# Denominator reduction moved from the Vector engine to the Scalar engine's accumulator output, with new semaphore counts

A Trainium2 kernel in raw Bass, reviewed for correctness before it was run.

## The reference

~~~python
import numpy as np
import jax
import jax.numpy as jnp
def _softmax(x, axis=-1):
    return jax.nn.softmax(x, axis=axis)
def _gelu(x):
    return jax.nn.gelu(x, approximate=True)
def _silu(x):
    return jax.nn.silu(x)
def _sigmoid(x):
    return jax.nn.sigmoid(x)
def _layernorm(x, axis=-1, eps=1e-05):
    m = jnp.mean(x, axis=axis, keepdims=True)
    v = jnp.var(x, axis=axis, keepdims=True)
    return (x - m) / jnp.sqrt(v + eps)
def _scatter_add(tgt, idx, src, axis=0):
    return tgt.at[idx].add(src)
def _segment_sum(src, seg, n):
    return jax.ops.segment_sum(src, seg, n)
kernel_name = 'mk_rec_standalone_d1_rec_r8_37c588'
def setup_inputs(seed: int=0):
    np.random.seed(seed)
    _w = jnp.asarray
    def _rec_inputs():
        import jax
        import jax.numpy as jnp
        _rk = jax.random.key(seed)
        r_behavior_embs = -0.000161372 + 0.999968 * jax.random.normal(jax.random.fold_in(_rk, 1), (2048, 200, 64), jnp.float32)
        r_pratical_seq_len = jax.random.randint(jax.random.fold_in(_rk, 2), (2048,), 1, 201, jnp.int32)
        return (r_behavior_embs, r_pratical_seq_len)
    r_behavior_embs, r_pratical_seq_len = _rec_inputs()
    def _L0_rec_setup():
        import jax, jax.numpy as jnp
        import numpy as np
        N, L, D, A, K = (1024, 200, 64, 5, 4)
        key = jax.random.key(seed)
        k1, k2, k3, k4, k5, k6 = jax.random.split(key, 6)
        return {'behavior_embs': jax.random.normal(k1, (N, L, D), dtype=jnp.float32), 'pratical_seq_len': jax.random.randint(k2, (N,), 1, L + 1), 'W1_w': jax.random.normal(k3, (A, D), dtype=jnp.float32) * (1.0 / np.sqrt(D)), 'W1_b': jax.random.normal(k4, (A,), dtype=jnp.float32) * 0.01, 'W2_w': jax.random.normal(k5, (K, A), dtype=jnp.float32) * (1.0 / np.sqrt(A)), 'W2_b': jax.random.normal(k6, (K,), dtype=jnp.float32) * 0.01}
    _L0_rec_all = _L0_rec_setup()
    _L0_rec_in = {k: v for k, v in _L0_rec_all.items() if k in ('W1_w', 'W1_b', 'W2_w', 'W2_b')}
    del _L0_rec_all
    return {'r_behavior_embs': r_behavior_embs, 'r_pratical_seq_len': r_pratical_seq_len, 'L0_rec_W1_w': _L0_rec_in['W1_w'], 'L0_rec_W1_b': _L0_rec_in['W1_b'], 'L0_rec_W2_w': _L0_rec_in['W2_w'], 'L0_rec_W2_b': _L0_rec_in['W2_b']}
def reference(r_behavior_embs, r_pratical_seq_len, L0_rec_W1_w, L0_rec_W1_b, L0_rec_W2_w, L0_rec_W2_b):
    import jax
    import jax.numpy as jnp
    def _L0_rec_ref(behavior_embs, pratical_seq_len, W1_w, W1_b, W2_w, W2_b):
        import jax, jax.numpy as jnp
        import numpy as np
        N, L, D, A, K = (1024, 200, 64, 5, 4)
        n, l, d = behavior_embs.shape
        valid = jnp.arange(l) < pratical_seq_len[:, None]
        h = behavior_embs
        s = jnp.tanh(jnp.einsum('nld,ad->nla', h, W1_w) + W1_b)
        s = jnp.einsum('nla,ka->nlk', s, W2_w) + W2_b
        s = jnp.where(valid[:, :, None], s, -jnp.inf)
        s = jnp.swapaxes(s, -1, -2)
        e = jnp.exp(s - jnp.max(s))
        denom = jnp.sum(e, axis=-1, keepdims=True)
        p = e / jnp.where(denom == 0, 1.0, denom)
        return jnp.einsum('nkl,nld->nkd', p, h)
    y = _L0_rec_ref(r_behavior_embs, r_pratical_seq_len, L0_rec_W1_w, L0_rec_W1_b, L0_rec_W2_w, L0_rec_W2_b)
    return y
_drawn_inputs = setup_inputs
def setup_inputs(seed=0):
    import zlib
    import numpy as np
    out = dict(_drawn_inputs(seed))
    spreads = {}
    factors = {'L0_rec_W1_b': 8.0, 'L0_rec_W2_b': 8.0}
    for name, (base, spread) in spreads.items():
        noise = np.random.default_rng([zlib.crc32(name.encode()), seed]).standard_normal(out[name].shape)
        drawn = base * np.exp(spread * noise) if base else spread * noise
        out[name] = jnp.asarray(drawn.astype(out[name].dtype))
    for name, factor in factors.items():
        out[name] = (out[name] * factor).astype(out[name].dtype)
    return out
~~~

## The kernel before

This version passed the check below.

~~~python
import concourse.bass as bass
from concourse import mybir
from contextlib import ExitStack
F32 = mybir.dt.float32
I32 = mybir.dt.int32
ALU = mybir.AluOpType
ACT = mybir.ActivationFunctionType
AX = mybir.AxisListType
N, L, D = 2048, 200, 64
A, K = 5, 4
P = 128
Q = 32
NQ = P // Q
SPAN = 40
T = L // SPAN
I = P // SPAN
PU = SPAN * I
G = 12
SLOTS = G * T
BS = G * I
NB = -(-N // BS)
LAST = N - BS
AGAIN = NB * BS - N
J = NQ
NJ = SLOTS // J
PAIRS = G // 2
SINGLES = G - 2 * NQ
ROWS = I * K
HB = D // Q
SH = 8
RING = 6
HALF = RING // 2
STORES = 16 * G
POOL_STORES = (3, 4)
LAG = 3
PEELED = LAG + RING
BIG = 1e30
EARLY = 6
assert SINGLES == NQ and SLOTS % J == 0 and (NB - PEELED) % RING == 0 and LAST >= 0 and D == 2 * Q
C_SAMPLE = 0
C_ONES = C_SAMPLE + I + 1
C_SEL = C_ONES + 2 * ROWS
C_W1 = C_SEL + 2 * 2 * T * K
C_W2 = C_W1 + NQ
C_TOKEN = C_W2 + 2 * NQ * J * 2
C_START = C_TOKEN + T
C_EYE = C_START + 1
C_ALL = C_EYE + P
R_HIDDEN = 0
R_HOLDS = R_HIDDEN + P
R_ALL = R_HOLDS + I * P
def shape_constants(np):
    c = np.zeros((P, C_ALL), np.float32)
    few = np.zeros((A, R_ALL), np.float32)
    p = np.arange(P)
    used = p < PU
    for i in range(I):
        here = used & (p // SPAN == i)
        c[:, C_SAMPLE + i] = np.where(here, 0.0, -BIG)
        few[0, R_HOLDS + i * P:R_HOLDS + (i + 1) * P] = here
        for g in range(2):
            c[:, C_ONES + g * ROWS + i * K:C_ONES + g * ROWS + (i + 1) * K] = here[:, None]
    for q in range(NQ):
        c[Q * q:Q * q + Q, C_W1 + q] = 1
    row, tile = p % Q, p // Q
    for g in range(2):
        for k in range(K):
            paired = (row < 2 * ROWS) & (row // ROWS == g) & (row % K == k)
            single = (row < ROWS) & (tile % 2 == g) & (row % K == k)
            for t in range(T):
                c[:, C_SEL + (t * 2 + g) * K + k] = paired
                c[:, C_SEL + ((T + t) * 2 + g) * K + k] = single
    for h in range(2):
        for q in range(NQ):
            for j in range(J):
                rows = slice(Q * j + A * q, Q * j + A * q + A)
                c[rows, C_W2 + (h * NQ + q) * 2 * J + (j // 2) * 4 + h * 2 + j % 2] = 1
    c[:, C_TOKEN:C_TOKEN + T] = np.arange(T) + 0.5
    c[:, C_START] = np.where(used, -T * (p % SPAN), 0)
    c[:, C_EYE:C_EYE + P] = np.eye(P)
    rows = p[row < NQ * A]
    few[rows % Q % A, R_HIDDEN + rows] = 1
    return c, few
def attention_pooling(nc, h, seq_len, w1, b1, w2, b2, consts, few_consts, zeros, out):
    out_rows = out.rearrange("n k d -> (n k) d")
    def batch_of(first):
        return h[bass.ds(first, BS)].rearrange("(g i) (r t) d -> (i r) g (t d)", i=I, t=T)
    with ExitStack() as ctx:
        def sb(name, shape, dt=F32):
            return ctx.enter_context(nc.sbuf_tensor(name, shape, dt))
        def ps(name, width):
            return ctx.enter_context(nc.psum_tensor(name, [P, 512], F32))
        def sem(name):
            return ctx.enter_context(nc.semaphore(name))
        tokens = [sb(f"tokens{r}", [P, SLOTS * D]) for r in range(RING)]
        tokens_t = [sb(f"tokens_t{x}", [P, SLOTS * D]) for x in range(2)]
        hidden = [sb(f"hidden{x}", [P, NJ * Q]) for x in range(2)]
        scores = [sb(f"scores{x}", [P, J * 2 * SH * K]) for x in range(2)]
        missing = sb("missing", [P, SLOTS])
        token_mask = [sb(f"token_mask{x}", [P, SLOTS]) for x in range(2)]
        biased = sb("biased", [P, SLOTS * K])
        masked = [sb(f"masked{x}", [P, SLOTS * K + 1]) for x in range(2)]
        row_max = [sb(f"row_max{x}", [P, 1]) for x in range(2)]
        top = [sb(f"top{x}", [P, 1]) for x in range(2)]
        exp_bias = [sb(f"exp_bias{x}", [P, I + 1]) for x in range(2)]
        weights = [sb(f"weights{x}", [P, SLOTS * ROWS]) for x in range(2)]
        weights_plain = [sb(f"weights_plain{x}", [P, SLOTS * K]) for x in range(2)]
        all_sums = sb("all_sums", [P, 2 * 2 * T * K])
        own_sums = sb("own_sums", [P, 2 * 2 * T * K])
        denom = sb("denom", [P, 2])
        denom_safe = sb("denom_safe", [P, 2])
        inverse = [sb(f"inverse{x}", [P, 2]) for x in range(2)]
        pooled = [sb(f"pooled{x}", [P, HALF, 3 * D]) for x in range(2)]
        lengths = sb("lengths", [1, N], I32)
        lengths_f = sb("lengths_f", [1, N])
        left = sb("left", [P, (NB + 1) * G])
        const = sb("const", [P, C_ALL])
        few_const = sb("few_const", [A, R_ALL])
        w1_rows = sb("w1_rows", [A, D])
        w2_b1_turned = sb("w2_b1_turned", [A, K + 1])
        w1_stat = sb("w1_stat", [P, HB * NQ * A])
        w2_stat = sb("w2_stat", [P, 2 * P])
        b1_rows = sb("b1_rows", [P, 1])
        b2_all = sb("b2_all", [P, K])
        layer1 = [ps(f"layer1_{x}", 512) for x in range(2)]
        layer2 = [ps(f"layer2_{x}", 512) for x in range(2)]
        sums = [ps(f"sums{x}", 512) for x in range(2)]
        denoms = [ps(f"denoms{x}", 512) for x in range(2)]
        loaded = [sem(f"loaded{r}") for r in range(RING)]
        loaded_first = [sem(f"loaded_first{j}") for j in range(J)]
        stored = [sem(f"stored{x}") for x in range(2)]
        last_stored = sem("last_stored")
        last_stored_pool = sem("last_stored_pool")
        small_loaded = sem("small_loaded")
        lengths_loaded = sem("lengths_loaded")
        b2_loaded = sem("b2_loaded")
        cleared = sem("cleared")
        zeros_loaded = sem("zeros_loaded")
        sides_cleared = sem("sides_cleared")
        left_ready = sem("left_ready")
        lengths_ready = sem("lengths_ready")
        lengths_spread = sem("lengths_spread")
        weights_spread = sem("weights_spread")
        stationary_ready = sem("stationary_ready")
        transposed = sem("transposed")
        layer1_done = sem("layer1_done")
        hidden_ready = sem("hidden_ready")
        layer2_done = sem("layer2_done")
        scores_ready = sem("scores_ready")
        missing_ready = sem("missing_ready")
        mask_ready = sem("mask_ready")
        biased_ready = sem("biased_ready")
        masked_ready = sem("masked_ready")
        row_max_ready = sem("row_max_ready")
        max_spread = sem("max_spread")
        top_ready = sem("top_ready")
        exp_bias_ready = sem("exp_bias_ready")
        weights_ready = sem("weights_ready")
        denoms_done = sem("denoms_done")
        sums_done = sem("sums_done")
        all_sums_ready = sem("all_sums_ready")
        own_sums_ready = sem("own_sums_ready")
        denom_ready = sem("denom_ready")
        denom_safe_ready = sem("denom_safe_ready")
        inverse_ready = sem("inverse_ready")
        pooled_ready = sem("pooled_ready")
        CLEARS = 2 * 2 + 2 + 1
        SMALL = 5 * 16
        whole = (NB - 1) * G
        rest = (whole - EARLY * G) // 2
        left_parts = [[(0, EARLY * G, 0)],
                      [(EARLY * G, rest, EARLY * BS)],
                      [(EARLY * G + rest, rest, EARLY * BS + rest * I), (whole, G, LAST)]]
        ind_rows = const[:, C_ONES:C_ONES + 2 * ROWS]
        stationary1 = w1_stat[:, :].rearrange("p (b m) -> p b m", b=HB)
        stationary2 = w2_stat[:, :].rearrange("p (h m) -> p h m", h=2)
        def after(eng, s, count):
            if not isinstance(count, int) or count > 0:
                eng.wait_ge(s, count)
        def steps(eng, work, end, peeled_end=0):
            loop_end = NB - peeled_end
            for n in range(PEELED):
                work(n, n % RING, n // RING)
            with eng.Fori(0, (loop_end - PEELED) // RING) as i:
                for u in range(PEELED, PEELED + RING):
                    work(i * RING + u, u % RING, i + u // RING)
            for n in range(loop_end, end):
                work(n, n % RING, n // RING)
        def store(eng, half, slot, n, first, signal, groups=range(G), skipped=0):
            dst = out_rows[bass.ds(first * K, n * BS * K)].rearrange("(s g r) d -> g r s d", s=n, g=G)
            for g in groups:
                c, row, col = (g // 2, g % 2 * ROWS, g % 2 * D) if g < 2 * NQ else (g - 2 * NQ, 0, 2 * D)
                skip = max(skipped - g * I, 0) * K
                if skip < ROWS:
                    src = pooled[half][Q * c + row + skip:Q * c + row + ROWS, slot:slot + n, col:col + D]
                    eng.dma_start(dst[g, skip:ROWS], src).then_inc(signal, 16)
        block = ctx.enter_context(nc.Block())
        @block.sync
        def _(sp):
            def load(r, first):
                sp.dma_start(tokens[r][0:PU, :].rearrange("p (g n) -> p g n", g=G),
                             batch_of(first)).then_inc(loaded[r], 16)
            def load_part(j):
                g = G // J
                sp.dma_start(tokens[0][0:PU, j * NJ * D:(j + 1) * NJ * D].rearrange("p (g n) -> p g n", g=g),
                             batch_of(0)[:, j * g:(j + 1) * g, :]).then_inc(loaded_first[j], 16)
            load_part(0)
            load_part(1)
            sp.dma_start(const[:, :], consts).then_inc(small_loaded, 16)
            sp.dma_start(few_const[:, :], few_consts).then_inc(small_loaded, 16)
            load_part(2)
            load_part(3)
            for b in range(1, RING):
                sp.wait_ge(sides_cleared, b)
                load(b, b * BS)
            with sp.Fori(0, NB // RING - 1) as i:
                for u in range(RING):
                    sp.wait_ge(sums_done, i * RING + (u + 1))
                    load(u, (i * RING + (RING + u)) * BS)
                    if u % HALF == HALF - 1:
                        sp.wait_ge(pooled_ready, i * RING + (u + 1))
                        store(sp, u // HALF, 0, HALF, (i * RING + (u - HALF + 1)) * BS, stored[u // HALF])
            for b in range(NB // RING * RING, NB):
                sp.wait_ge(sums_done, b - RING + 1)
                load(b % RING, min(b * BS, LAST))
            for b in range(NB // RING * RING - RING + HALF - 1, NB - 1, HALF):
                sp.wait_ge(pooled_ready, b + 1)
                store(sp, b % RING // HALF, 0, HALF, (b - HALF + 1) * BS, stored[b % RING // HALF])
            sp.wait_ge(pooled_ready, NB - 1)
            store(sp, 0, 0, HALF - 1, (NB - HALF) * BS, last_stored, groups=range(G - POOL_STORES[0]))
            sp.wait_ge(pooled_ready, NB)
            store(sp, 0, HALF - 1, 1, LAST, last_stored, groups=range(G - POOL_STORES[1]), skipped=AGAIN)
            sp.wait_ge(stored[0], STORES * (NB // RING))
            sp.wait_ge(stored[1], STORES * (NB // RING))
            sp.wait_ge(last_stored, 16 * (2 * G - sum(POOL_STORES) - AGAIN // I))
        @block.gpsimd
        def _(pool):
            edge = P - Q
            for r in range(1, RING):
                nc.gpsimd.memset(tokens[r][edge:P, :], 0.0).then_inc(sides_cleared, 1)
            pool.wait_ge(sides_cleared, RING - 1)
            pool.wait_ge(cleared, CLEARS)
            pool.wait_ge(b2_loaded, 16)
            pool.wait_ge(small_loaded, SMALL)
            def count_missing(b):
                nc.gpsimd.tensor_tensor(
                    missing[:, :].rearrange("p (c t g) -> p c t g", c=PAIRS, t=T),
                    left[:, bass.ds(b * G, G)].rearrange("p (c g) -> p c g", g=2).unsqueeze(2).to_broadcast(
                        [P, PAIRS, T, 2]),
                    const[:, C_TOKEN:C_TOKEN + T].unsqueeze(1).unsqueeze(3).to_broadcast([P, PAIRS, T, 2]),
                    ALU.subtract).then_inc(missing_ready, 1)
            def make_mask(x):
                nc.gpsimd.tensor_scalar(token_mask[x][:, :], missing[:, :], 0.0, 2 * BIG,
                                        ALU.min, ALU.mult).then_inc(mask_ready, 1)
            def select_sums(b):
                pool.wait_ge(all_sums_ready, b + 1)
                after(pool, denom_ready, b)
                nc.gpsimd.tensor_tensor(own_sums[:, :], all_sums[:, :], const[:, C_SEL:C_SEL + 4 * T * K],
                                        ALU.mult).then_inc(own_sums_ready, 1)
            def mask_scores(b, r, turn):
                x = r % 2
                pool.wait_ge(scores_ready, b + 1)
                nc.gpsimd.tensor_tensor(
                    biased[:, :].rearrange("p (h s k) -> p h s k", h=J // 2, k=K),
                    scores[x][:, :].rearrange("p (h s k) -> p h s k", h=J // 2, k=K)[:, :, 0:2 * NJ, :],
                    b2_all[:, :].unsqueeze(1).unsqueeze(1).to_broadcast([P, J // 2, 2 * NJ, K]), ALU.add
                ).then_inc(biased_ready, 1)
                pool.wait_ge(biased_ready, b + 1)
                pool.wait_ge(mask_ready, b + 1)
                after(pool, weights_ready, b - 1)
                nc.gpsimd.tensor_tensor(
                    masked[x][:, 0:SLOTS * K].rearrange("p (s k) -> p s k", k=K),
                    biased[:, :].rearrange("p (s k) -> p s k", k=K),
                    token_mask[x][:, :].unsqueeze(2).to_broadcast([P, SLOTS, K]), ALU.add
                ).then_inc(masked_ready, 1)
                if isinstance(b, int) and b + 1 == EARLY:
                    pool.wait_ge(left_ready, 3)
                count_missing(b + 1)
                pool.wait_ge(missing_ready, b + 2)
                after(pool, masked_ready, b)
                if not isinstance(b, int) or b >= 1:
                    select_sums(b - 1)
                make_mask(1 - x)
                pool.wait_ge(top_ready, b + 1)
                nc.gpsimd.tensor_tensor(exp_bias[x][:, :], const[:, C_SAMPLE:C_SAMPLE + I + 1],
                                        top[x][:, 0:1].to_broadcast([P, I + 1]),
                                        ALU.subtract).then_inc(exp_bias_ready, 1)
            pool.wait_ge(left_ready, 1)
            count_missing(0)
            pool.wait_ge(missing_ready, 1)
            make_mask(0)
            steps(pool, mask_scores, NB)
            select_sums(NB - 1)
            pool.wait_ge(pooled_ready, NB - 1)
            store(pool, 0, 0, HALF - 1, (NB - HALF) * BS, last_stored_pool, groups=range(G - POOL_STORES[0], G))
            pool.wait_ge(pooled_ready, NB)
            store(pool, 0, HALF - 1, 1, LAST, last_stored_pool, groups=range(G - POOL_STORES[1], G))
            pool.wait_ge(last_stored_pool, 16 * sum(POOL_STORES))
        @block.vector
        def _(dve):
            for banks, width in ((layer1, NJ * Q), (denoms, 4 * T * K)):
                for bank in banks:
                    nc.vector.memset(bank[:, 0:width], 0.0).then_inc(cleared, 1)
            for x in range(2):
                nc.vector.memset(masked[x][:, SLOTS * K:], -BIG / 10).then_inc(cleared, 1)
            nc.vector.memset(left[:, NB * G:], 0.0).then_inc(cleared, 1)
            dve.wait_ge(cleared, CLEARS)
            dve.wait_ge(lengths_loaded, 16)
            nc.vector.tensor_copy(lengths_f[:, :], lengths[:, :]).then_inc(lengths_ready, 1)
            def place_weights():
                dve.wait_ge(small_loaded, SMALL)
                dve.wait_ge(weights_spread, 1)
                nc.vector.tensor_copy(b1_rows[:, :], layer1[1][:, HB * A + K:HB * A + K + 1]).then_inc(stationary_ready, 1)
                nc.vector.tensor_tensor(
                    w1_stat[:, :].rearrange("p (b q a) -> p b q a", b=HB, q=NQ),
                    layer1[1][:, 0:HB * A].rearrange("p (b a) -> p b a", b=HB).unsqueeze(2).to_broadcast([P, HB, NQ, A]),
                    const[:, C_W1:C_W1 + NQ].unsqueeze(1).unsqueeze(3).to_broadcast([P, HB, NQ, A]),
                    ALU.mult).then_inc(stationary_ready, 1)
                places = 2 * NQ * J * 2
                nc.vector.tensor_tensor(
                    w2_stat[:, :].rearrange("p (m k) -> p m k", k=K),
                    layer1[1][:, HB * A:HB * A + K].unsqueeze(1).to_broadcast([P, places, K]),
                    const[:, C_W2:C_W2 + places].unsqueeze(2).to_broadcast([P, places, K]),
                    ALU.mult).then_inc(stationary_ready, 1)
            def transpose_tokens(r, first, end):
                cols = slice(first * NJ * D, end * NJ * D)
                nc.vector.transpose(tokens_t[r % 2][:, cols], tokens[r][:, cols]).then_inc(transposed, 1)
            def invert(m, y):
                dve.wait_ge(denom_safe_ready, m + 1)
                after(dve, pooled_ready, m - 1)
                nc.vector.reciprocal(inverse[y][:, :], denom_safe[:, :]).then_inc(inverse_ready, 1)
            def step(n, r, turn):
                x, y = r % 2, (r + 1) % 2
                steady = not isinstance(n, int)
                tokens_here = steady or n < NB
                scores_here = steady or 2 <= n < NB + 2
                denoms_here = steady or 3 <= n
                if scores_here:
                    dve.wait_ge(layer2_done, n - 1)
                    after(dve, masked_ready, n - 3)
                    nc.vector.transpose(
                        scores[x][:, :].rearrange("p (m s k) -> p s m k", m=J, s=SH),
                        layer2[x][:, 0:SH * Q].rearrange("p (s m k) -> p s m k", s=SH, m=J)).then_inc(scores_ready, 1)
                if steady or 4 <= n <= NB:
                    invert(n - 4, x)
                if tokens_here:
                    if steady or n:
                        dve.wait_ge(loaded[r], turn * 16 if r == 0 else turn * 16 + 16)
                    else:
                        dve.wait_ge(zeros_loaded, 16)
                        dve.wait_ge(loaded_first[0], 16)
                        dve.wait_ge(loaded_first[1], 16)
                    after(dve, layer1_done, n - 1)
                    transpose_tokens(r, 0, 2)
                    if not steady and n == 0:
                        place_weights()
                if scores_here:
                    dve.wait_ge(masked_ready, n - 1)
                    nc.vector.reduce_max(row_max[x][:, :], masked[x][:, :], AX.X).then_inc(row_max_ready, 1)
                if tokens_here:
                    if not steady and n == 0:
                        dve.wait_ge(loaded_first[2], 16)
                    transpose_tokens(r, 2, 3)
                if scores_here:
                    dve.wait_ge(max_spread, n - 1)
                    nc.vector.reduce_max(top[x][:, :], layer2[x][:, SH * Q:SH * Q + P], AX.X).then_inc(top_ready, 1)
                if denoms_here:
                    dve.wait_ge(own_sums_ready, n - 2)
                    nc.vector.reduce_sum(denom[:, :], own_sums[:, :].rearrange("p (r s) -> p r s", r=2),
                                         AX.X).then_inc(denom_ready, 1)
                if tokens_here:
                    if not steady and n == 0:
                        dve.wait_ge(loaded_first[3], 16)
                    transpose_tokens(r, 3, 4)
                if denoms_here:
                    dve.wait_ge(denom_ready, n - 2)
                    after(dve, inverse_ready, n - 3)
                    nc.vector.scalar_tensor_tensor(denom_safe[:, :], denom[:, :], 0.0, denom[:, :],
                                                   ALU.is_equal, ALU.add).then_inc(denom_safe_ready, 1)
                if not steady and n >= NB:
                    invert(n - 3, y)
            steps(dve, step, NB + LAG)
        @block.tensor
        def _(pe):
            def spread_lengths(part, bank):
                at = left_parts[part][0][0]
                for col, n, first in left_parts[part]:
                    for i in range(I):
                        last = nc.tensor.matmul(bank[:, col - at:col - at + n],
                                                few_const[0:1, R_HOLDS + i * P:R_HOLDS + (i + 1) * P],
                                                lengths_f[0:1, first + i:first + i + I * (n - 1) + 1:I],
                                                start=(i == 0), stop=(i == I - 1))
                last.then_inc(lengths_spread, 1)
            def first_layer(n, x):
                after(pe, hidden_ready, n - 1)
                for j in range(J):
                    half = tokens_t[x][:, j // 2 * 2 * NJ * D:(j // 2 + 1) * 2 * NJ * D].rearrange(
                        "p (c g t b r) -> p g b c t r", g=2, t=T, b=HB, r=Q)
                    if j % 2 == 0:
                        pe.wait_ge(transposed, n * 3 + (1 if j == 0 else 3))
                    for b in range(HB):
                        last = nc.tensor.matmul(layer1[x][Q * j:Q * j + NQ * A, 0:NJ * Q], stationary1[:, b, :],
                                                half[:, j % 2, b], start=(b == 0), stop=(b == HB - 1),
                                                tile_position=(0, Q * j))
                last.then_inc(layer1_done, 1)
            def denominators(b, x):
                pe.wait_ge(weights_ready, b + 1)
                after(pe, all_sums_ready, b - 1)
                plain = weights_plain[x][:, :].rearrange("p (c s) -> p c s", c=PAIRS)
                for c in range(NQ):
                    single = NQ + c // 2
                    last = nc.tensor.matmul(denoms[x][Q * c:Q * c + 2 * ROWS, 0:4 * T * K], ind_rows,
                                            plain[:, c:single + 1:single - c, :],
                                            start=True, stop=True, tile_position=(0, Q * c))
                last.then_inc(denoms_done, 1)
            def sums_of_pairs(b, r, x, slots):
                if 0 in slots:
                    after(pe, pooled_ready, b - 1)
                buf = tokens[r][:, :].rearrange("p (c g t d) -> p c g t d", c=PAIRS, g=2, t=T)
                w = weights[x][:, :].rearrange("p (c t m) -> p c t m", c=PAIRS, t=T)
                for t in slots:
                    for c in range(NQ):
                        nc.tensor.matmul(sums[x][Q * c:Q * c + 2 * ROWS, 0:2 * D], w[:, c, t, :], buf[:, c, :, t, :],
                                         start=(t == 0), stop=(t == T - 1), tile_position=(0, Q * c))
            def sums_of_singles(r, x):
                buf = tokens[r][:, :].rearrange("p (c g t d) -> p c g t d", c=PAIRS, g=2, t=T)
                w = weights[x][:, :].rearrange("p (c t m) -> p c t m", c=PAIRS, t=T)
                for t in range(T):
                    for c in range(NQ):
                        pair, g = NQ + c // 2, c % 2
                        last = nc.tensor.matmul(sums[x][Q * c:Q * c + ROWS, 2 * D:3 * D],
                                                w[:, pair, t, g * ROWS:(g + 1) * ROWS], buf[:, pair, g, t, :],
                                                start=(t == 0), stop=(t == T - 1), tile_position=(0, Q * c))
                last.then_inc(sums_done, 1)
            def spread_max(b, x):
                pe.wait_ge(row_max_ready, b + 1)
                nc.tensor.transpose(layer2[x][:, SH * Q:SH * Q + P], row_max[x][:, 0:1].to_broadcast([P, P]),
                                    const[:, C_EYE:C_EYE + P]).then_inc(max_spread, 1)
            def second_layer(n, x):
                pe.wait_ge(hidden_ready, n + 1)
                after(pe, top_ready, n - 1)
                for half, n_slots in ((0, SH), (1, NJ - SH)):
                    last = nc.tensor.matmul(layer2[x][:, 0:n_slots * Q], stationary2[:, half, :],
                                            hidden[x][:, half * SH * Q:(half * SH + n_slots) * Q],
                                            start=(half == 0), stop=(half == 1))
                last.then_inc(layer2_done, 1)
            def step(n, r, turn):
                x = r % 2
                steady = not isinstance(n, int)
                layers = steady or n < NB
                summed = steady or n >= 2
                last_layers = not steady and n == NB - 1
                ahead = T if steady or n < NB - 1 else 3 if last_layers else 2
                if layers:
                    first_layer(n, x)
                if not steady and n == 0:
                    spread_lengths(1, sums[0])
                    spread_lengths(2, sums[1])
                    pe.wait_ge(left_ready, 1)
                if not steady and n == 2:
                    pe.wait_ge(left_ready, 3)
                if summed:
                    denominators(n - 2, x)
                    sums_of_pairs(n - 2, (r - 2) % RING, x, range(ahead))
                if steady or 1 <= n < NB + 1:
                    spread_max(n - 1, 1 - x)
                if last_layers:
                    second_layer(n, x)
                if summed:
                    if ahead < T:
                        sums_of_pairs(n - 2, (r - 2) % RING, x, range(ahead, T))
                    sums_of_singles((r - 2) % RING, x)
                if layers and not last_layers:
                    second_layer(n, x)
            pe.wait_ge(cleared, CLEARS)
            pe.wait_ge(small_loaded, SMALL)
            for b in range(HB):
                for q in range(NQ):
                    nc.tensor.matmul(layer1[1][Q * q:Q * q + Q, b * A:(b + 1) * A], w1_rows[:, b * Q:(b + 1) * Q],
                                     const[0:A, C_EYE:C_EYE + A], start=True, stop=True, tile_position=(0, Q * q))
            nc.tensor.matmul(layer1[1][:, HB * A:HB * A + K + 1], few_const[:, R_HIDDEN:R_HIDDEN + P],
                             w2_b1_turned[:, :], start=True, stop=True).then_inc(weights_spread, 1)
            pe.wait_ge(lengths_ready, 1)
            spread_lengths(0, layer2[0])
            pe.wait_ge(stationary_ready, 3)
            steps(pe, step, NB + 2, peeled_end=RING)
        @block.scalar
        def _(act):
            act.dma_start(lengths[:, :], seq_len.unsqueeze(0)).then_inc(lengths_loaded, 16)
            act.dma_start(tokens[0][PU:P, :], zeros).then_inc(zeros_loaded, 16)
            act.dma_start(w1_rows[:, :], w1).then_inc(small_loaded, 16)
            with nc.allow_non_contiguous_dma(reason="a few weights"):
                act.dma_start(w2_b1_turned[:, 0:K], w2.rearrange("k a -> a k")).then_inc(small_loaded, 16)
                act.dma_start(w2_b1_turned[:, K:], b1.unsqueeze(1)).then_inc(small_loaded, 16)
            act.dma_start(b2_all[:, :], b2.unsqueeze(0).to_broadcast([P, K])).then_inc(b2_loaded, 16)
            def keep_left(part, bank):
                at = left_parts[part][0][0]
                end = left_parts[part][-1][0] + left_parts[part][-1][1]
                act.wait_ge(lengths_spread, part + 1)
                nc.scalar.activation(left[:, at:end], bank[:, 0:end - at],
                                     ACT.Identity, bias=const[:, C_START:C_START + 1]).then_inc(left_ready, 1)
            act.wait_ge(small_loaded, SMALL)
            keep_left(0, layer2[0])
            act.wait_ge(stationary_ready, 3)
            def step(n, r, turn):
                x, y = r % 2, (r + 1) % 2
                if not isinstance(n, int) or 1 <= n < NB + 1:
                    act.wait_ge(layer1_done, n)
                    after(act, layer2_done, n - 2)
                    nc.scalar.activation(hidden[y][:, :], layer1[y][:, 0:NJ * Q], ACT.Tanh,
                                         bias=b1_rows[:, 0:1]).then_inc(hidden_ready, 1)
                if isinstance(n, int) and n == 1:
                    keep_left(1, sums[0])
                    keep_left(2, sums[1])
                if not isinstance(n, int) or 3 <= n:
                    act.wait_ge(denoms_done, n - 2)
                    after(act, own_sums_ready, n - 3)
                    nc.scalar.copy(all_sums[:, :], denoms[y][:, 0:4 * T * K]).then_inc(all_sums_ready, 1)
                if not isinstance(n, int) or 2 <= n < NB + 2:
                    act.wait_ge(exp_bias_ready, n - 1)
                    after(act, sums_done, n - 3)
                    source = masked[x][:, 0:SLOTS * K].rearrange("p (s k) -> p s k", k=K)
                    for i in range(I):
                        nc.scalar.activation(
                            weights[x][:, :].rearrange("p (s i k) -> p s i k", i=I, k=K)[:, :, i, :],
                            source, ACT.Exp, bias=exp_bias[x][:, i:i + 1])
                    nc.scalar.activation(weights_plain[x][:, :], masked[x][:, 0:SLOTS * K], ACT.Exp,
                                         bias=exp_bias[x][:, I:I + 1]).then_inc(weights_ready, 1)
                if not isinstance(n, int) or 3 <= n:
                    act.wait_ge(sums_done, n - 2)
                    act.wait_ge(inverse_ready, n - 2)
                    half, slot = (r - LAG) % RING // HALF, (r - LAG) % HALF
                    after(act, stored[half], (turn - (1 if r < LAG else 0)) * STORES)
                    for part, cols in enumerate((slice(0, 2 * D), slice(2 * D, 3 * D))):
                        ins = nc.scalar.activation(pooled[half][:, slot, cols], sums[y][:, cols], ACT.Copy,
                                                   scale=inverse[y][:, part:part + 1])
                    ins.then_inc(pooled_ready, 1)
            steps(act, step, NB + LAG)
_INS = ["r_behavior_embs", "r_pratical_seq_len", "L0_rec_W1_w", "L0_rec_W1_b", "L0_rec_W2_w", "L0_rec_W2_b"]
def kernel(**inputs):
    import numpy as _np
    import concourse.bacc as _bacc
    from concourse import mybir as _mybir
    from concourse.bass_utils import run_bass_kernel_spmd as _run
    nc = _bacc.Bacc("TRN2", target_bir_lowering=False, num_devices=1)
    arrays = {f"in_{name}_dram": _np.ascontiguousarray(inputs[name]) for name in _INS}
    arrays["in_consts_dram"], arrays["in_few_consts_dram"] = shape_constants(_np)
    arrays["in_zeros_dram"] = _np.zeros((P - PU, SLOTS * D), _np.float32)
    args = [nc.dram_tensor(name, a.shape, _mybir.dt.from_np(a.dtype), kind="ExternalInput").ap()
            for name, a in arrays.items()]
    args.append(nc.dram_tensor("out_0_dram", (N, K, D), F32, kind="ExternalOutput").ap())
    attention_pooling(nc, *args)
    r = _run(nc, [arrays], core_ids=[0])
    return r.results[0]["out_0_dram"]
~~~

## The change

The sum of the selected softmax denominators leaves the busy Vector queue. After copying the denominators out of PSUM, the Scalar engine runs two Copy activations over the halves of `own_sums`, and `accum_out` puts each half's sum into one column of `denom`. The elementwise result goes to a scratch tile, `added`. `denom_ready` now rises by two per batch, and the waits in Pool and Vector are scaled to match.

~~~diff
--- before.py
+++ after.py
@@ -106,8 +106,9 @@
         weights = [sb(f"weights{x}", [P, SLOTS * ROWS]) for x in range(2)]
         weights_plain = [sb(f"weights_plain{x}", [P, SLOTS * K]) for x in range(2)]
         all_sums = sb("all_sums", [P, 2 * 2 * T * K])
         own_sums = sb("own_sums", [P, 2 * 2 * T * K])
+        added = sb("added", [P, 2 * T * K])
         denom = sb("denom", [P, 2])
         denom_safe = sb("denom_safe", [P, 2])
         inverse = [sb(f"inverse{x}", [P, 2]) for x in range(2)]
         pooled = [sb(f"pooled{x}", [P, HALF, 3 * D]) for x in range(2)]
@@ -253,9 +254,9 @@
                 nc.gpsimd.tensor_scalar(token_mask[x][:, :], missing[:, :], 0.0, 2 * BIG,
                                         ALU.min, ALU.mult).then_inc(mask_ready, 1)
             def select_sums(b):
                 pool.wait_ge(all_sums_ready, b + 1)
-                after(pool, denom_ready, b)
+                after(pool, denom_ready, b * 2)
                 nc.gpsimd.tensor_tensor(own_sums[:, :], all_sums[:, :], const[:, C_SEL:C_SEL + 4 * T * K],
                                         ALU.mult).then_inc(own_sums_ready, 1)
             def mask_scores(b, r, turn):
                 x = r % 2
@@ -363,18 +364,14 @@
                     transpose_tokens(r, 2, 3)
                 if scores_here:
                     dve.wait_ge(max_spread, n - 1)
                     nc.vector.reduce_max(top[x][:, :], layer2[x][:, SH * Q:SH * Q + P], AX.X).then_inc(top_ready, 1)
-                if denoms_here:
-                    dve.wait_ge(own_sums_ready, n - 2)
-                    nc.vector.reduce_sum(denom[:, :], own_sums[:, :].rearrange("p (r s) -> p r s", r=2),
-                                         AX.X).then_inc(denom_ready, 1)
                 if tokens_here:
                     if not steady and n == 0:
                         dve.wait_ge(loaded_first[3], 16)
                     transpose_tokens(r, 3, 4)
                 if denoms_here:
-                    dve.wait_ge(denom_ready, n - 2)
+                    dve.wait_ge(denom_ready, (n - 2) * 2)
                     after(dve, inverse_ready, n - 3)
                     nc.vector.scalar_tensor_tensor(denom_safe[:, :], denom[:, :], 0.0, denom[:, :],
                                                    ALU.is_equal, ALU.add).then_inc(denom_safe_ready, 1)
                 if not steady and n >= NB:
@@ -515,8 +512,13 @@
                 if not isinstance(n, int) or 3 <= n:
                     act.wait_ge(denoms_done, n - 2)
                     after(act, own_sums_ready, n - 3)
                     nc.scalar.copy(all_sums[:, :], denoms[y][:, 0:4 * T * K]).then_inc(all_sums_ready, 1)
+                    act.wait_ge(own_sums_ready, n - 2)
+                    after(act, denom_safe_ready, n - 3)
+                    for part in range(2):
+                        nc.scalar.activation(added[:, :], own_sums[:, part * 2 * T * K:(part + 1) * 2 * T * K], ACT.Copy,
+                                             accum_out=denom[:, part:part + 1]).then_inc(denom_ready, 1)
                 if not isinstance(n, int) or 2 <= n < NB + 2:
                     act.wait_ge(exp_bias_ready, n - 1)
                     after(act, sums_done, n - 3)
                     source = masked[x][:, 0:SLOTS * K].rearrange("p (s k) -> p s k", k=K)
~~~

## The check

The check is the build for the chip, then a run in the instruction-level simulator with its race detector on. The run must end, and the outputs must be finite and agree with the reference within bounds. The ways it can end:

A. it passes
B. a data race: two accesses to the same memory (SBUF, PSUM or DRAM) that nothing orders, a PSUM bank conflict among them
C. a semaphore race: a wait that different increments can meet, or an increment or clear that is not ordered with a wait and can change what the wait sees
D. deadlock or hang: instructions wait on each other for ever, whether the build finds the cycle, the simulator stops, or the run times out
E. NaN or inf turns up in an output or on the way
F. wrong values: finite, but they differ from the reference by more than the check allows
G. a read of memory that was never written or still holds another tile's data, or an access out of bounds
H. the build refuses the kernel: no space, an operand or instruction that the hardware rules do not allow, or a check of the builder such as low-precision accumulation
I. the chip stops the program with an error

## The review, before the run

**`denom`.** ACT step n writes the two columns for batch n-3. DVE reads them after `dve.wait_ge(denom_ready, (n - 2) * 2)`, and batches 0..n-3 give exactly 2(n-2) increments. Before overwriting, ACT has `after(act, denom_safe_ready, n - 3)`, which is met by DVE step n-1, the last reader. At n=3 the count is 0 and the wait is skipped, which is correct. Safe.

**`own_sums`.** Pool writes batch b in `select_sums(b)`. ACT reads it after `act.wait_ge(own_sums_ready, n - 2)`. Pool overwrites after `after(pool, denom_ready, b * 2)`, so both halves of batch b-1 have been read. Safe.

**`all_sums`, `denoms`.** These waits are unchanged. PE still waits for `all_sums_ready`, and ACT still waits for `own_sums_ready` n-3 before its copy.

**Lost transitive order.** DVE no longer waits for `own_sums_ready` directly, but `denom_ready` comes from ACT after ACT's own wait on it. The one DVE instruction now in front of that wait is `transpose_tokens(r, 3, 4)`, which relies on `loaded` and `layer1_done`. Pool's masked, biased and exp_bias reuse rests on `weights_ready` and `top_ready`, not on `denom_ready`. Safe.

**Deadlock.**
- ACT step n waits for `select_sums(n-3)`, which runs in Pool trip n-2, before that trip's `top_ready` wait and before exp_bias.
- That trip needs `scores_ready` n-1, from the start of DVE step n. It also needs `weights_ready` n-3 (ACT step n-2) and `all_sums_ready` n-2, which ACT has just raised.
- DVE scores need layer 2 of batch n-2, whose hidden values come from ACT step n-1. There is no cycle.
- Start: ACT step 3 needs Pool trip 1, which needs DVE step 3; PE step 1 and ACT step 2 feed that.
- Tail: ACT step NB+2 needs `select_sums(NB - 1)` after Pool's loop, which needs only `all_sums_ready` NB and `denom_ready` 2(NB-1). NB is 57, so the final count is 114.

**Semaphores.** ACT alone increments `denom_ready`, in order, and every wait is an even total. No ambiguity.

**Shapes and numerics.** `own_sums` is [P, 80]; the slices 0:40 and 40:80 match the old `(r s)` split. Everything is fp32. The unused PSUM rows were zeroed by memset. `added` is never read, and both `denom` columns are written before use. Copy is in every activation table set by the Trainium skill's page "ScalarE: Activation LUTs", so no table switch arises.

**`added`.** This deserves the least trust. Both passes of `for part in range(2):` write the whole of `added[:, :]`, the same 40 columns on 128 partitions. Nothing is waited on between them. The first pass raises `denom_ready` to 2(n-3)+1, but ACT never waits for that value before issuing the second.

Across trips the buffer is ordered, because `denom_safe_ready` n-3 implies both earlier writes finished. Within one trip only issue order on one engine stands between two writes of the same bytes.

The rest of the kernel does not rely on issue order when non-PE instructions of one engine touch the same bytes. `after(dve, inverse_ready, n - 3)` is a self-wait for a write after a read of `denom_safe`. `pool.wait_ge(biased_ready, b + 1)` is a self-wait for a read after a write. Other repeated ACT writes without a wait, `pooled` by columns and `weights` by `i`, are disjoint.

The one comparable pattern is matmul accumulation on PE, a special case. If the detector accepts in-order writes on one engine this passes; if it asks for a semaphore as elsewhere, this pair is reported in ACT step 3, its first run. Two scratch halves, or a wait on the odd count, would close it.

Chances: A 0.39, B 0.52, C 0.01, D 0.02, E 0.01, F 0.02, G 0.01, H 0.02, I 0.00.

Forecast: B

## The result

The version failed with a data race.

~~~text
RaceCondition: Single-core race (core 0)
WRITE(added) without proper synchronization with prior op WRITE(added) which is Activation instruction #18, but this WRITE is only synchronized with Activation instructions through #17.
Prior Instruction I-2450 : ACT Activation wait:S[own_sums_ready]>=1 out=[dt.float32@added_set:[[40, 128], [1, 40]], dt.float32@denom_set:[[2, 128], [1, 1]]] in=[dt.float32@own_sums_set:[[80, 128], [1, 40]], 0, 1, 0] func=ActivationFunctionType.Copy  update:S[denom_ready]++1
Current Instruction I-2451 : ACT Activation out=[dt.float32@added_set:[[40, 128], [1, 40]], dt.float32@denom_set+1:[[2, 128], [1, 1]]] in=[dt.float32@own_sums_set+40:[[80, 128], [1, 40]], 0, 1, 0] func=ActivationFunctionType.Copy  update:S[denom_ready]++1
~~~

## The repair

A later version passed the same check. Against the failing version:

~~~diff
--- before.py
+++ after.py
@@ -107,7 +107,7 @@
         weights_plain = [sb(f"weights_plain{x}", [P, SLOTS * K]) for x in range(2)]
         all_sums = sb("all_sums", [P, 2 * 2 * T * K])
         own_sums = sb("own_sums", [P, 2 * 2 * T * K])
-        added = sb("added", [P, 2 * T * K])
+        added = sb("added", [P, 2 * 2 * T * K])
         denom = sb("denom", [P, 2])
         denom_safe = sb("denom_safe", [P, 2])
         inverse = [sb(f"inverse{x}", [P, 2]) for x in range(2)]
@@ -516,7 +516,8 @@
                     act.wait_ge(own_sums_ready, n - 2)
                     after(act, denom_safe_ready, n - 3)
                     for part in range(2):
-                        nc.scalar.activation(added[:, :], own_sums[:, part * 2 * T * K:(part + 1) * 2 * T * K], ACT.Copy,
+                        cols = slice(part * 2 * T * K, (part + 1) * 2 * T * K)
+                        nc.scalar.activation(added[:, cols], own_sums[:, cols], ACT.Copy,
                                              accum_out=denom[:, part:part + 1]).then_inc(denom_ready, 1)
                 if not isinstance(n, int) or 2 <= n < NB + 2:
                     act.wait_ge(exp_bias_ready, n - 1)
~~~

## Which parts matter

Each of these was run through the same check:

- only the part of the repair at lines 110 to 110 (from `added = sb("added", [P, 2 * T * K])`) of the failing version: was refused by the build ("AssertionError: activation free size mismatch: AP[0] has 80 elements per partition, AP[1] has 40 elements per partition /   line 484, in attention_pooling: @block.scalar /   line 540, in _: steps(act, step, NB + LAG)")
- only the part of the repair at lines 519 to 519 (from `nc.scalar.activation(added[:, :], own_sums[:, part * 2 * T * K:(part +`) of the failing version: was refused by the build ("IndexError: slice (Some(40), Some(80), None) for dimension 1 is out of range [0, 40] for [128, 40] /   line 484, in attention_pooling: @block.scalar /   line 541, in _: steps(act, step, NB + LAG)")

## Why

The race is between two writes to the scratch tile `added`, both issued by the Scalar engine within one trip.

**The lines.** The change allocates `added = sb("added", [P, 2 * T * K])`. With T = 5 and K = 4 that is 40 columns. The loop `for part in range(2):` then issues two Copy activations, each with `added[:, :]` as output. Both write all 40 columns on 128 partitions, as the message prints: `dt.float32@added_set:[[40, 128], [1, 40]]` in both instructions. Of the outputs, only the `accum_out` columns differ, `denom_set` and `denom_set+1`, and the report does not name `denom` as the racing tensor.

**The trip.** The prior instruction carries `wait:S[own_sums_ready]>=1`. In ACT step n that wait is `act.wait_ge(own_sums_ready, n - 2)`, so n = 3, the first step that contains the new code. `after(act, denom_safe_ready, n - 3)` has count 0 there and emits nothing.

**The numbers.** The ACT block issues:
- six `dma_start` calls (1 to 6);
- `keep_left(0, ...)` (7);
- in step 1, the Tanh and two `keep_left` activations (8 to 10);
- in step 2, the Tanh, three Exp writes of `weights` (I = 3) and `weights_plain` (11 to 15);
- in step 3, the Tanh (16), the copy to `all_sums` (17) and the first write of `added` (18).

The second write is 19. This count agrees with the message if DMA starts are numbered among the engine's instructions; that is an inference from the match.

**Why it is ordered through #17 and no further.** The copy raises `all_sums_ready`. Pool waits for that in `select_sums`, then raises `own_sums_ready`, which ACT awaits. That chain proves #17 complete. #18 raises `denom_ready` on completion, but ACT waits for nothing between #18 and #19; the message shows no wait on I-2451. Issue order on one engine is not taken as ordering the two writes.

**The repair.** It allocates 80 columns and gives each pass its own half through `cols`, the slice already used on `own_sums`. The two outputs no longer share a byte, so no order between them is needed. This removes the overlap itself. Both changed places are needed: the larger tile alone is refused with a free size mismatch of 80 against 40, and the slicing alone is refused as out of range of `[128, 40]`. Naming the slice once as `cols` for both operands is only tidiness.

Each half is written again one trip later. ACT step n+1 waits for `denom_safe_ready` n-2, which DVE raises after `denom_ready` has reached 2(n-2), the total after both passes of step n. The cross-trip pair was therefore already ordered. The repaired version passes.

**Not settled.** Keeping 40 columns and making ACT wait for the odd `denom_ready` count between the passes should also order the pair; not run. Moving the sum to the Scalar engine, the doubled counts on `denom_ready` and the removal of the Vector reduction are not themselves the fault, although the move is what brought in the two scratch writes; all stay in the passing version.

## On a chip

By the code, probably no harm to the result: nothing reads `added`, so the outcome of two writes to it cannot reach the output, and the two `accum_out` columns are separate. Nothing shown measures how a chip completes two unsynchronised Scalar engine writes to the same bytes.

## The review in hindsight

The review was right. The deciding step was to compare the outputs of the two passes: "Both passes of `for part in range(2):` write the whole of `added[:, :]`", with "Nothing is waited on between them." It separated this from the cross-trip reuse, which it showed to be ordered, and named ACT step 3 as the first occurrence. That matches the printed `own_sums_ready` count of 1.

The comparison with the kernel's own self-waits, such as `after(dve, inverse_ready, n - 3)`, and with the disjoint `weights` and `pooled` writes was the useful evidence on whether issue order suffices. One of the two cures it offered, two scratch halves, is the repair that passed.

It left the detector's rule conditional and gave 0.39 to passing. The code offered no example of unordered overlapping writes on this engine that passed, so a firmer forecast was available. No statement in it is contradicted by the run.

## What to carry to other kernels

When a reduction is moved onto an accumulator output, the elementwise output is still a write and needs the same ordering as any other buffer, even if nobody reads it. In an unrolled pair of Scalar, Vector or Pool instructions on one engine, compare the output ranges: if they overlap, the second needs a wait or an explicit drain before it that proves the first complete, or each needs its own range. A semaphore that the first instruction raises orders nothing on its own engine until that engine waits for it, either directly or through another engine's semaphore that was raised after a wait for it, as `own_sums_ready` did here for #17.
